# A change to a kernel

A Trainium2 kernel in Tile. Each change is traced through the code before it is run; then its result is given, and at the end why.

## The inputs

From the reference program:

~~~python
kernel_name = 'mk_decoder_preln_d1_seqx_r4_9ad3fe'
~~~

The reference program's inputs, by name, type and shape:

~~~text
x: float32 [16, 128, 256]
ctx_1024: float32 [16, 128, 256]
L0_attn_latent_w: float32 [256, 72]
L0_attn_latent_b: float32 [72]
L0_attn_Wd_w: float32 [16, 256, 72]
L0_attn_Wd_b: float32 [16, 72]
L0_attn_out_w: float32 [1152, 256]
L0_attn_out_b: float32 [256]
L0_xattn_w: float32 [1, 1, 256]
L0_xattn_u: float32 [1, 1, 256]
L0_ffn_router_w: float32 [8, 256]
L0_ffn_w_gate: float32 [8, 512, 256]
L0_ffn_w_up: float32 [8, 512, 256]
L0_ffn_w_down: float32 [8, 256, 512]
~~~

## The kernel

This version passes the check below.

~~~python
from contextlib import ExitStack
import concourse.bass as bass
import concourse.tile as tile
from concourse import mybir
from concourse.bass import ts
from concourse.masks import make_identity
from concourse._compat import with_exitstack
F32 = mybir.dt.float32
BF16 = mybir.dt.bfloat16
I32 = mybir.dt.int32
AF = mybir.ActivationFunctionType
ALU = mybir.AluOpType
AX = mybir.AxisListType
PSUM = bass.MemoryType.PSUM
DRAM = bass.MemoryType.DRAM
P = 128
B = 16
T = 128
N = B * T
C = 256
NC = C // P
H = 16
L = 72
E = 8
F = 512
NF = F // P
GB = 2
NG = B // GB
GT = GB * T
HG = 4
NHG = H // HG
NU = B * NHG
UG = GB * NHG
NP = H // 2
LB = P - L
LR = L - LB
RB = 4
EPS = 1e-5
JITTER2 = 0.02
NEG = -3.0e38
WU0 = NC * F
WD0 = 2 * NC * F
WE = 2 * NC * F + NF * C
AHEAD = 3
LW = 4
def sure(b):
    return (2 * b * T - E * (P - 1) + P - 1) // P
FIRST_B = (8, 12)
S1 = [sure(FIRST_B[0]), sure(FIRST_B[1]) - sure(FIRST_B[0])]
SF = sum(S1)
S3 = 8
assert SF + S3 <= sure(B)
S2 = (2 * N + E * (P - 1)) // P - SF - S3
NS = SF + S2 + S3
SKIP = 3
RARE = range(SF + S2 - SKIP, SF + S2)
ORDER = [j for j in range(NS) if j not in RARE]
SLOT0 = NU
TILES = [[0], [1], [2], [3], [NP], [4], [5, 6], [7]]
TILES_1 = [[], [], [0], [1], [2, 3], [NP, 4], [5, 6], [7]]
@with_exitstack
def decoder_kernel(
    ctx: ExitStack,
    tc: tile.TileContext,
    x: bass.AP,
    cx: bass.AP,
    latw: bass.AP,
    latb: bass.AP,
    latb_c: bass.AP,
    wq: bass.AP,
    bq: bass.AP,
    outw: bass.AP,
    outb: bass.AP,
    dec: bass.AP,
    bonus: bass.AP,
    rw: bass.AP,
    wg: bass.AP,
    wu: bass.AP,
    wd: bass.AP,
    out: bass.AP,
):
    nc = tc.nc
    const = ctx.enter_context(tc.tile_pool(name="const", bufs=1))
    xpool = ctx.enter_context(tc.tile_pool(name="xpool", bufs=7))
    small = ctx.enter_context(tc.tile_pool(name="small", bufs=4))
    rows_p = ctx.enter_context(tc.tile_pool(name="rows", bufs=2))
    xr_p = ctx.enter_context(tc.tile_pool(name="xr", bufs=AHEAD + 1))
    rp = ctx.enter_context(tc.tile_pool(name="rp", bufs=1))
    late = ctx.enter_context(tc.tile_pool(name="late", bufs=2))
    psum = ctx.enter_context(tc.tile_pool(name="psum", bufs=2, space=PSUM))
    dram = ctx.enter_context(tc.tile_pool(name="dram", bufs=1, space=DRAM))
    st = ctx.enter_context(ExitStack())
    gpool = ctx.enter_context(tc.tile_pool(name="gpool", bufs=2))
    wk = ctx.enter_context(tc.tile_pool(name="wk", bufs=2))
    wpool = st.enter_context(tc.tile_pool(name="wpool", bufs=1))
    qpool = st.enter_context(tc.tile_pool(name="qpool", bufs=5))
    xn2 = dram.tile([N, C], F32, tag="xn2", name="xn2")
    lists = dram.tile([E * N + P, LW], I32, tag="lists", name="lists")
    acc = dram.tile([N + P, C], F32, tag="acc", name="acc")
    out2 = out.rearrange("b t c -> (b t) c")
    ctx.enter_context(tc.manual_schedule())
    def bank(tag, name, bufs=2):
        return psum.tile([P, 512], F32, tag=tag, name=name, bufs=bufs)
    xs, cxs = {}, {}
    def load_x(b):
        xt = xpool.tile([P, C], F32, tag="x", name=f"x_{b}")
        nc.sync.dma_start(xt, x[b])
        xs[b] = xt
    def load_ctx(b):
        t = late.tile([P, NC, T], F32, tag="cx", name=f"cx_{b}", bufs=2)
        nc.sync.dma_start(t, cx[b])
        cxs[b] = t
    load_x(0)
    xs[1] = xpool.tile([P, C], F32, tag="x", name="x_1")
    nc.scalar.dma_start(xs[1], x[1])
    latw_sb = const.tile([P, NC, L], F32, tag="latw", name="latw_sb")
    nc.scalar.dma_start(latw_sb, latw)
    bq_sb = const.tile([P, NP + 1], F32, tag="bq", name="bq_sb")
    bq2 = bq.rearrange("l (i o) -> l i o", o=2)
    nc.scalar.dma_start(bq_sb[0:L, 0:NP], bq2[:, :, 0])
    nc.scalar.dma_start(bq_sb[L:P, 0:NP], bq2[0:LB, :, 1])
    latb_c_sb = const.tile([L, 1], F32, tag="latbc", name="latb_c_sb")
    nc.scalar.dma_start(latb_c_sb, latb_c)
    nc.scalar.dma_start(
        bq_sb[:, NP : NP + 1], bq[LB:L].rearrange("r (i o) -> (r i) o", o=2)[:, 1:2]
    )
    wq_sb = wpool.tile([P, NC, NP, 2 * L], F32, tag="wq", name="wq_sb")
    for u in range(2):
        for c in range(NC):
            nc.sync.dma_start(
                wq_sb[:, c, ts(u, HG)],
                wq[:, c, ts(u, 2 * HG)].rearrange("p (i o) l -> p i (o l)", o=2),
            )
    for b in range(GB, 2 * GB):
        load_x(b)
    dec_sb = const.tile([P, NC], F32, tag="dec", name="dec_sb")
    nc.sync.dma_start(dec_sb, dec)
    u_sb = const.tile([P, NC], F32, tag="u", name="u_sb")
    nc.sync.dma_start(u_sb, bonus)
    load_ctx(0)
    outb_sb = const.tile([P, C], F32, tag="outb", name="outb_sb")
    nc.sync.dma_start(outb_sb, outb.to_broadcast([P, C]))
    rw_sb = const.tile([P, NC, E], F32, tag="rw", name="rw_sb")
    nc.sync.dma_start(rw_sb, rw)
    outw_sb = const.tile([P, NP + 1, C], F32, tag="outw", name="outw_sb")
    def load_outw():
        outw2 = outw.rearrange("l (i o) c -> l i o c", o=2)
        nc.sync.dma_start(outw_sb[0:L, 0:NP, :], outw2[:, :, 0, :])
        nc.sync.dma_start(outw_sb[L:P, 0:NP, :], outw2[0:LB, :, 1, :])
        nc.sync.dma_start(
            outw_sb[:, NP, :], outw[LB:L].rearrange("r (i o) c -> (r i) o c", o=2)[:, 1, :]
        )
    ident = const.tile([P, P], F32, tag="ident", name="ident")
    make_identity(nc, ident)
    mhalf = const.tile([P, GB], F32, tag="mhalf", name="mhalf")
    nc.gpsimd.memset(mhalf, -0.5)
    rev = const.tile([P, E], F32, tag="rev", name="rev")
    eid = const.tile([P, E], F32, tag="eid", name="eid")
    ebase = const.tile([P, E], F32, tag="ebase", name="ebase")
    before = const.tile([P, P], F32, tag="before", name="before")
    ones = const.tile([P, P], F32, tag="ones", name="ones")
    iotas = const.tile([P, max(*S1, S2, S3)], F32, tag="iotas", name="iotas")
    seg = const.tile([P, E], F32, tag="seg", name="seg")
    taken = const.tile([P, E], F32, tag="taken", name="taken")
    ewt = const.tile([P, NC, 2, T], F32, tag="ewt", name="ewt")
    ew = const.tile([P, NC], F32, tag="ew", name="ew")
    identb = wpool.tile([P, P], BF16, tag="identb", name="identb")
    maskb = wpool.tile([P, HG, T], BF16, tag="maskb", name="maskb")
    QL = N // P
    blank = const.tile([P, QL, LW], I32, tag="blank", name="blank")
    def masks():
        nc.gpsimd.tensor_copy(identb, ident)
        nc.gpsimd.memset(maskb, 0.0)
        nc.gpsimd.affine_select(
            out=maskb,
            in_=maskb,
            compare_op=ALU.is_ge,
            fill=NEG,
            base=0,
            pattern=[[0, HG], [-1, T]],
            channel_multiplier=1,
        )
    def decays():
        nc.scalar.activation(ew, dec_sb, AF.Exp)
        nc.gpsimd.memset(ewt, 1.0)
        nc.gpsimd.memset(ewt[:, :, :, 0:1], 0.0)
        nc.gpsimd.memset(ewt[:, :, :, T - 1 : T], 0.0)
        for c in range(NC):
            nc.gpsimd.tensor_scalar_mul(ewt[:, c], ewt[:, c], ew[:, c : c + 1])
    def constants():
        for t, step, base in ((rev, -1, E), (eid, 1, 0), (ebase, N, 0)):
            nc.gpsimd.iota(
                t,
                pattern=[[step, E]],
                base=base,
                channel_multiplier=0,
                allow_small_or_imprecise_dtypes=True,
            )
        nc.gpsimd.memset(before, 1.0)
        nc.gpsimd.affine_select(
            out=before,
            in_=before,
            compare_op=ALU.is_gt,
            fill=0.0,
            base=0,
            pattern=[[1, P]],
            channel_multiplier=-1,
        )
        nc.gpsimd.memset(ones, 1.0)
        nc.gpsimd.iota(
            iotas,
            pattern=[[1, max(*S1, S2, S3)]],
            base=0,
            channel_multiplier=0,
            allow_small_or_imprecise_dtypes=True,
        )
        nc.gpsimd.memset(seg, 1.0)
        nc.gpsimd.memset(taken, 0.0)
        nc.gpsimd.memset(blank, 0)
        place = blank[:, :, 1]
        nc.gpsimd.iota(place, pattern=[[1, QL]], base=0, channel_multiplier=QL)
        nc.vector.tensor_single_scalar(place, place, P - 1, ALU.bitwise_and)
        nc.vector.tensor_single_scalar(place, place, N, ALU.bitwise_or)
    def blanks():
        for e in range(E):
            nc.sync.dma_start(lists[ts(e, N), :].rearrange("(p q) w -> p q w", p=P), blank)
        nc.sync.dma_start(
            lists[E * N : E * N + P, :].rearrange("(p q) w -> p q w", q=QL), blank[0 : P // QL]
        )
    wall = const.tile([P, E, WE], F32, tag="wall", name="wall")
    def load_expert(e, k):
        if k == 0:
            nc.sync.dma_start(wall[:, e, 0:WU0], wg[e].rearrange("p c f -> p (c f)"))
        if k == 1:
            nc.sync.dma_start(wall[:, e, WU0:WD0], wu[e].rearrange("p c f -> p (c f)"))
        if k == 2:
            nc.sync.dma_start(wall[:, e, WD0:WE], wd[e].rearrange("p f c -> p (f c)"))
    def rstd_of(var, n, name):
        nc.vector.tensor_scalar_add(var, var, EPS)
        rs = small.tile([P, GB], F32, tag="rs", name=f"rs_{name}")
        nc.gpsimd.tensor_tensor(rs[:, :n], var, mhalf[:, :n], ALU.pow)
        return rs
    def stats(mv, src, name):
        bn = small.tile([P, 6], F32, tag="bn", name=f"bn_{name}")
        nc.vector.bn_stats(bn, src)
        nc.vector.bn_aggr(mv, bn)
    mva, rsa, xns, pxns, xnT, kvT, kvN, q, qrest = {}, {}, {}, {}, {}, {}, {}, {}, {}
    def group_stats(g):
        mva[g] = small.tile([P, GB, 2], F32, tag="mv4", name=f"mv4_{g}", bufs=2)
        for i in range(GB):
            stats(mva[g][:, i, :], xs[g * GB + i], f"a{g}_{i}")
        rsa[g] = rstd_of(mva[g][:, :, 1], GB, f"a{g}")
    def less_mean(mean, rs, n, name):
        nb = small.tile([P, GB], F32, tag="nb", name=f"nb_{name}")
        nc.vector.scalar_tensor_tensor(nb[:, :n], mean, -1.0, rs[:, :n], ALU.mult, ALU.mult)
        return nb
    def group_norm(g):
        mv, rs = mva.pop(g), rsa.pop(g)
        xns[g] = []
        nb = less_mean(mv[:, :, 0], rs, GB, f"a{g}") if g else None
        for i in range(GB):
            xt = xs[g * GB + i]
            xn = wk.tile([P, C], F32, tag="xn", name=f"xn_{g}_{i}")
            if g:
                nc.scalar.activation(
                    xn, xt, AF.Identity, bias=nb[:, i : i + 1], scale=rs[:, i : i + 1]
                )
            else:
                nc.vector.tensor_scalar(
                    xn, xt, mv[:, i, 0:1], rs[:, i : i + 1], ALU.subtract, ALU.mult
                )
            xns[g].append(xn)
    def group_bias(g):
        for i in range(GB):
            xt = xs[g * GB + i]
            nc.gpsimd.tensor_add(xt, xt, outb_sb)
    def group_turn(g):
        pxns[g] = bank("t", f"pxn_{g}").rearrange("p (i c t) -> p i c t", i=GB, c=NC)
        for i, xn in enumerate(xns.pop(g)):
            for c in range(NC):
                nc.tensor.transpose(pxns[g][:, i, c, :], xn[:, ts(c, P)], ident)
    def group_turned(g):
        nT = gpool.tile([P, NC, GT], F32, tag="xnT", name=f"xnT_{g}")
        nc.vector.tensor_copy(
            nT.rearrange("p c (i t) -> p i c t", i=GB), pxns.pop(g)
        )
        xnT[g] = nT
    pks = {}
    def group_latents(g):
        pk = bank("mm", f"pk_{g}")
        for c in range(NC):
            nc.tensor.matmul(
                pk[:L, :GT],
                latw_sb[:, c, :],
                xnT[g][:, c, :],
                start=(c == 0),
                stop=(c == NC - 1),
            )
        pks[g] = pk
    def group_latents_out(g):
        kT = gpool.tile([L, GT], F32, tag="kvT", name=f"kvT_{g}")
        nc.vector.tensor_scalar_add(kT, pks.pop(g)[:L, :GT], latb_c_sb)
        kvT[g] = kT
    def group_values(g):
        pn = bank("t", f"pn_{g}")
        for i in range(GB):
            nc.tensor.transpose(pn[:, ts(i, L)], kvT[g][:, ts(i, T)], ident[:L, :L])
        pks[g] = pn
    def group_values_out(g):
        kN = gpool.tile([P, GB * L], F32, tag="kvN", name=f"kvN_{g}")
        nc.vector.tensor_copy(kN, pks.pop(g)[:, : GB * L])
        kvN[g] = kN
    wqr_sb = wpool.tile([P, NC, LR, NP], F32, tag="wqr", name="wqr_sb")
    def query_tile(g, i):
        u, j = divmod(i, HG)
        if i == NP:
            qrest[g] = qpool.tile([P, GT], F32, tag="qr", name=f"qr_{g}", bufs=1)
            to = qrest[g]
            w = wqr_sb.rearrange("p c r i -> p c (r i)")
        else:
            if j == 0:
                q[g, 2 * u] = qpool.tile([P, HG, GT], F32, tag="q", name=f"q_{g}_{2 * u}")
            to = q[g, 2 * u][:, j, :]
            w = wq_sb[:, :, i, 0:P]
        pq = bank("mm", f"pq_{g}_{i}")
        for c in range(NC):
            nc.tensor.matmul(
                pq[:, :GT], w[:, c, :], xnT[g][:, c, :], start=(c == 0), stop=(c == NC - 1)
            )
        return pq, to
    def query_tile_out(g, i, pq, to):
        nc.scalar.activation(to, pq[:, :GT], AF.Identity, bias=bq_sb[:, i : i + 1], scale=0.25)
    qds = {}
    def rest_queries(g):
        qds[g] = dram.tile([P, GT], F32, tag="qd", name=f"qd_{g}", bufs=2)
        nc.sync.dma_start(qds[g], qrest[g])
    def odd_queries(g, u):
        qb = qpool.tile([L, HG, GT], F32, tag="q", name=f"q_{g}_{2 * u + 1}")
        nc.sync.dma_start(qb[0:LB], q[g, 2 * u][L:P])
        if g == 0:
            for j in range(HG):
                nc.sync.dma_start(qb[LB:L, j, :], qrest[g][u * HG + j : P : NP, :])
        else:
            qd = qds[g].rearrange("(r i) t -> r i t", i=NP)
            nc.sync.dma_start(qb[LB:L], qd[:, ts(u, HG), :])
        q[g, 2 * u + 1] = qb
    pss, probs, sums_of, pts, aTs, pys, yP, yds, pos = {}, {}, {}, {}, {}, {}, {}, {}, {}
    def scores(b, hg):
        g, i = divmod(b, GB)
        ps = bank("s", f"ps_{b}_{hg}").rearrange("p (j t) -> p j t", j=HG)
        nc.tensor.matmul(ps, identb, maskb, start=True, stop=False)
        for j in range(HG):
            nc.tensor.matmul(
                ps[:, j, :],
                q[g, hg][0:L, j, ts(i, T)],
                kvT[g][:, ts(i, T)],
                start=False,
                stop=(j == HG - 1),
            )
        pss[b, hg] = ps
    def maxima(b, hg):
        ps = pss[b, hg]
        nm = small.tile([P, HG], F32, tag="nm", name=f"nm_{b}_{hg}")
        nc.vector.tensor_reduce(nm, ps, AX.X, ALU.max, negate=True)
        sums_of[b, hg] = nm
    def exps(b, hg):
        ps, nm = pss.pop((b, hg)), sums_of[b, hg]
        pr = wk.tile([P, HG, T], F32, tag="pr", name=f"pr_{b}_{hg}", bufs=3)
        sums = small.tile([P, HG], F32, tag="sums", name=f"sums_{b}_{hg}")
        for j in range(HG):
            nc.scalar.activation(
                pr[:, j, :],
                ps[:, j, :],
                AF.Exp,
                bias=nm[:, j : j + 1],
                accum_out=sums[:, j : j + 1],
            )
        probs[b, hg], sums_of[b, hg] = pr, sums
    def normalize(b, hg):
        pr, sums = probs[b, hg], sums_of.pop((b, hg))
        rsum = small.tile([P, HG], F32, tag="rsum", name=f"rsum_{b}_{hg}")
        nc.vector.reciprocal(rsum, sums)
        nc.gpsimd.tensor_mul(pr, pr, rsum.unsqueeze(2).to_broadcast([P, HG, T]))
    def turn_probs(b, hg):
        pt = bank("t", f"pt_{b}_{hg}").rearrange("p (j t) -> p j t", j=HG)
        pr = probs.pop((b, hg))
        for j in range(HG):
            nc.tensor.transpose(pt[:, j, :], pr[:, j, :], ident)
        aT = wk.tile([P, HG, T], F32, tag="aT", name=f"aT_{b}_{hg}")
        nc.scalar.copy(aT, pt)
        aTs[b, hg] = aT
    def values(b, hg):
        g, i = divmod(b, GB)
        py = bank("y", f"py_{b}_{hg}", bufs=1).rearrange("p (j t) -> p j t", j=HG)
        nc.tensor.matmul(
            py[:L], kvN[g][:, ts(i, L)], aTs.pop((b, hg)), start=True, stop=True
        )
        pys[b, hg] = py
    def values_out(b, hg):
        py = pys.pop((b, hg))
        if hg == 0:
            yP[b] = late.tile([P, NP + 1, T], F32, tag="yP", name=f"yP_{b}")
            yds[b] = dram.tile([LR, NP, T], F32, tag="yd", name=f"yd_{b}", bufs=2)
        yp, u = yP[b], hg // 2
        if hg % 2 == 0:
            nc.scalar.copy(yp[0:L, ts(u, HG), :], py[:L])
        else:
            yb = late.tile([L, HG, T], F32, tag="yB", name=f"yB_{b}_{hg}", bufs=2)
            nc.scalar.copy(yb, py[:L])
            nc.sync.dma_start(yp[L:P, ts(u, HG), :], yb[0:LB])
            nc.sync.dma_start(yds[b][:, ts(u, HG), :], yb[LB:L])
    def rest_values(b):
        nc.sync.dma_start(yP[b][:, NP, :], yds.pop(b).rearrange("r i t -> (r i) t"))
    def project(b, tiles):
        if 0 in tiles:
            pos[b] = bank("o", f"po_{b}", bufs=1)
        for i in tiles:
            nc.tensor.matmul(
                pos[b][:, :C], yP[b][:, i, :], outw_sb[:, i, :], start=(i == 0), stop=(i == NP)
            )
    kvs, ss, bws, mvb, rsb, en, pws, mvc, rsc, rows = {}, {}, {}, {}, {}, {}, {}, {}, {}, {}
    def wkv_exps(b):
        v = cxs.pop(b)
        kv = late.tile([P, NC, 2, T], F32, tag="kv", name=f"kv_{b}", bufs=1)
        s = late.tile([P, NC, 2, T], F32, tag="S", name=f"S_{b}", bufs=2)
        nc.scalar.activation(kv[:, :, 1, :], v, AF.Exp)
        for c in range(NC):
            nc.scalar.activation(s[:, c, 1, :], v[:, c, :], AF.Exp, bias=u_sb[:, c : c + 1])
        nc.gpsimd.tensor_mul(kv[:, :, 0, :], kv[:, :, 1, :], v)
        nc.gpsimd.tensor_mul(s[:, :, 0, :], s[:, :, 1, :], v)
        kvs[b], ss[b] = kv, s
    decay = ewt.rearrange("p c a t -> p (c a t)")
    def wkv_back(b):
        bw = late.tile([P, NC * 2, T], F32, tag="bw", name=f"bw_{b}", bufs=1)
        nc.vector.tensor_tensor_scan(
            bw.rearrange("p r t -> p (r t)")[:, ::-1],
            decay[:, ::-1],
            kvs[b].rearrange("p c a t -> p (c a t)")[:, ::-1],
            0.0,
            ALU.mult,
            ALU.add,
        )
        bws[b] = bw
    def wkv_back_add(b):
        s, bw = ss[b].rearrange("p c a t -> p (c a) t"), bws.pop(b)
        nc.gpsimd.tensor_add(s[:, :, 0 : T - 1], s[:, :, 0 : T - 1], bw[:, :, 1:T])
    def wkv_forth(b):
        kv = kvs[b].rearrange("p c a t -> p (c a t)")
        nc.vector.tensor_tensor_scan(kv, decay, kv, 0.0, ALU.mult, ALU.add)
    def wkv_forth_add(b):
        s, kv = ss[b].rearrange("p c a t -> p (c a) t"), kvs.pop(b)
        fw = kv.rearrange("p c a t -> p (c a) t")
        nc.gpsimd.tensor_add(s[:, :, 1:T], s[:, :, 1:T], fw[:, :, 0 : T - 1])
    def residual(b):
        xt = xs[b]
        yP.pop(b)
        nc.vector.tensor_add(xt, pos.pop(b)[:, :C], xt)
        mvb[b] = small.tile([P, 2], F32, tag="mvb", name=f"mvb_{b}")
        stats(mvb[b], xt, f"b{b}")
        rsb[b] = rstd_of(mvb[b][:, 1:2], 1, f"b{b}")
    def receptance(b):
        t = small.tile([P, 2], F32, tag="nr", name=f"nr_{b}")
        nc.vector.tensor_scalar_mul(t[:, 0:1], rsb.pop(b)[:, 0:1], -1.0)
        nc.vector.scalar_tensor_tensor(
            t[:, 1:2], mvb.pop(b)[:, 0:1], -1.0, t[:, 0:1], ALU.mult, ALU.mult
        )
        rsb[b] = t
    def receptance_exp(b):
        t = rsb.pop(b)
        en[b] = late.tile([P, C], F32, tag="r", name=f"r_{b}", bufs=2)
        nc.scalar.activation(en[b], xs[b], AF.Exp, bias=t[:, 1:2], scale=t[:, 0:1])
    def wkv_turn(b):
        s = ss.pop(b)
        pw = bank("t", f"pw_{b}").rearrange("p (a c t) -> p a c t", a=2, c=NC)
        for a in (1, 0):
            for c in range(NC):
                nc.tensor.transpose(pw[:, a, c, :], s[:, c, a, :], ident)
        pws[b] = pw.rearrange("p a c t -> p a (c t)")
    def mix_1(b):
        nc.vector.scalar_tensor_tensor(en[b], en[b], 1.0, pws[b][:, 1, :], ALU.add, ALU.mult)
    def mix_2(b):
        r = en.pop(b)
        nc.vector.reciprocal(r, r)
        nc.vector.tensor_mul(r, pws.pop(b)[:, 0, :], r)
        nc.gpsimd.tensor_add(xs[b], xs[b], r)
    def store_sum(b):
        nc.sync.dma_start(acc[ts(b, T), :], xs[b])
    def mix_stats(b):
        mvc[b] = small.tile([P, 2], F32, tag="mvc", name=f"mvc_{b}")
        stats(mvc[b], xs[b], f"c{b}")
        rsc[b] = rstd_of(mvc[b][:, 1:2], 1, f"c{b}")
    def mix_shift(b):
        mvc[b] = less_mean(mvc[b][:, 0:1], rsc[b], 1, f"c{b}")
    def mix_row(b):
        n2 = rows_p.tile([P, C], F32, tag="row", name=f"row_{b}")
        nc.scalar.activation(
            n2, xs.pop(b), AF.Identity, bias=mvc.pop(b)[:, 0:1], scale=rsc.pop(b)[:, 0:1]
        )
        rows[b] = n2
    def store_row(b):
        nc.sync.dma_start(xn2[ts(b, T), :], rows.pop(b))
    lg, x2Ts, routes = {}, {}, {}
    def logits_turn(b):
        n2 = rows[b]
        pt = bank("t", f"px2_{b}")
        for c in range(NC):
            nc.tensor.transpose(pt[:, ts(c, T)], n2[:, ts(c, P)], ident)
        x2Ts[b] = pt
    def logits_turned(b):
        x2T = late.tile([P, NC, T], F32, tag="x2T", name=f"x2T_{b}", bufs=1)
        nc.vector.tensor_copy(x2T, x2Ts.pop(b)[:, : NC * T].rearrange("p (c t) -> p c t", c=NC))
        x2Ts[b] = x2T
    def logits(b):
        x2T = x2Ts.pop(b)
        pl = bank("mm", f"pl_{b}")
        for c in range(NC):
            nc.tensor.matmul(
                pl[:, :E], x2T[:, c, :], rw_sb[:, c, :], start=(c == 0), stop=(c == NC - 1)
            )
        x2Ts[b] = pl
    def pair(name, r):
        return small.tile([P, RB, 2, E], F32, tag=name, name=f"{name}_{r}", bufs=1)
    def logits_out(b):
        r, k = divmod(b, RB)
        if k == 0:
            lg[r] = pair("src", r)
        nc.vector.tensor_copy(lg[r][:, k, 0, :], x2Ts.pop(b)[:, :E])
    def route(r):
        src = lg.pop(r)
        logits = src[:, :, 0, :]
        def tok(name):
            return small.tile([P, RB, 2], F32, tag=name, name=f"{name}_{r}", bufs=1)
        def over(t):
            return t.unsqueeze(2).to_broadcast([P, RB, E])
        revb = rev.unsqueeze(1).to_broadcast([P, RB, E])
        oh, d, kp = pair("oh", r), pair("d", r), pair("kp", r)
        m, first, g = tok("m"), tok("first"), tok("g")
        ab = small.tile([P, RB, E], F32, tag="ab", name=f"ab_{r}", bufs=1)
        nc.vector.scalar_tensor_tensor(ab, logits, -1.0, logits, ALU.mult, ALU.max)
        for n in range(2):
            s, o = src[:, :, n, :], oh[:, :, n, :]
            nc.vector.tensor_reduce(m[:, :, n], s, AX.X, ALU.max)
            nc.vector.tensor_tensor(o, s, over(m[:, :, n]), ALU.is_equal)
            nc.vector.tensor_mul(o, o, revb)
            nc.vector.tensor_reduce(first[:, :, n], o, AX.X, ALU.max)
            nc.vector.tensor_tensor(o, o, over(first[:, :, n]), ALU.is_equal)
            if n == 0:
                nc.vector.scalar_tensor_tensor(src[:, :, 1, :], o, NEG, s, ALU.mult, ALU.add)
            yield
        sel = small.tile([P, RB, E], F32, tag="sel", name=f"sel_{r}", bufs=1)
        nc.vector.tensor_add(sel, oh[:, :, 0, :], oh[:, :, 1, :])
        for n in range(2):
            nc.vector.tensor_sub(d[:, :, n, :], over(m[:, :, n]), src[:, :, n, :])
            nc.vector.tensor_tensor(kp[:, :, n, :], ab, over(m[:, :, n]), ALU.max)
        nc.vector.scalar_tensor_tensor(kp, kp, JITTER2, d, ALU.mult, ALU.is_ge)
        nc.scalar.activation(d, d, AF.Exp, scale=-1.0)
        yield
        pf = bank("mm", f"pf_{r}")[:, 0 : RB * E].rearrange("p (r e) -> p r e", e=E)
        nc.tensor.matmul(pf, before, sel, start=True, stop=False)
        for k in range(1, RB):
            nc.tensor.matmul(pf[:, k:RB, :], ones, sel[:, 0 : RB - k, :], start=False, stop=False)
        nc.tensor.matmul(
            pf, ones, taken.unsqueeze(1).to_broadcast([P, RB, E]), start=False, stop=True
        )
        nc.vector.tensor_mul(d, d, kp)
        nc.vector.tensor_reduce(g, d, AX.X, ALU.add)
        nc.vector.reciprocal(g, g)
        entry = small.tile([P, RB, 2, LW], I32, tag="entry", name=f"entry_{r}", bufs=1)
        nc.gpsimd.memset(entry[:, :, :, 3], 0)
        for w in range(2):
            nc.gpsimd.iota(
                entry[:, :, :, w],
                pattern=[[T, RB], [0, 2]],
                base=r * RB * T,
                channel_multiplier=1,
            )
        nc.gpsimd.tensor_copy(entry[:, :, :, 2].bitcast(F32), g)
        yield
        pos = small.tile([P, RB, E], F32, tag="pos", name=f"pos_{r}", bufs=1)
        nc.vector.tensor_tensor(
            pos, pf, ebase.unsqueeze(1).to_broadcast([P, RB, E]), ALU.add
        )
        for n in range(2):
            nc.vector.tensor_mul(d[:, :, n, :], oh[:, :, n, :], pos)
        placef = tok("placef")
        nc.vector.tensor_reduce(placef, d, AX.X, ALU.add)
        place = small.tile([P, RB, 2], I32, tag="place", name=f"place_{r}", bufs=1)
        nc.vector.tensor_copy(place, placef)
        new = small.tile([P, E], F32, tag="new", name=f"new_{r}", bufs=1)
        nc.vector.tensor_reduce(new, sel.rearrange("p r e -> p e r"), AX.X, ALU.add)
        nc.vector.tensor_add(taken, taken, new)
        yield
        for k in range(RB):
            for n in range(2):
                i = nc.gpsimd.indirect_dma_start(
                    out=lists,
                    out_offset=bass.IndirectOffsetOnAxis(ap=place[:, k, n : n + 1], axis=0),
                    in_=entry[:, k, n, :],
                    in_offset=None,
                )
                tc.declare_no_dep(i.ins, group="places", reason="entries of their own")
                tc.add_to_no_dep_group("places", i.ins)
                nc.gpsimd.memset(pad, 0.0)
                yield
    pad = const.tile([P, 1], F32, tag="pad", name="pad")
    def counts(name):
        pc = bank("mm", f"pc{name}")
        nc.tensor.matmul(pc[:, 0:E], ones, taken, start=True, stop=True)
        c = rp.tile([P, E], F32, tag=f"cnt{name}", name=f"cnt{name}")
        nc.vector.tensor_copy(c, pc[:, 0:E])
        return c
    def whole(c, add, name):
        f = rp.tile([P, E], F32, tag=f"wf{name}", name=f"wf{name}")
        nc.vector.tensor_scalar_add(f, c, float(add))
        i = rp.tile([P, E], I32, tag=f"wi{name}", name=f"wi{name}")
        nc.vector.tensor_copy(i, f)
        nc.vector.tensor_single_scalar(i, i, 7, ALU.logical_shift_right)
        nc.vector.tensor_copy(f, i)
        return f
    def table(slots, sizes, skip, name, rows=N):
        cum = rp.tile([P, E], F32, tag=f"cum{name}", name=f"cum{name}")
        nc.vector.tensor_tensor_scan(cum, seg, sizes, 0.0, ALU.mult, ALU.add)
        lead = rp.tile([P, E], F32, tag=f"lead{name}", name=f"lead{name}")
        nc.vector.tensor_sub(lead, cum, sizes)
        if skip is not None:
            nc.vector.tensor_sub(lead, lead, skip)
        io = iotas[:, 0:slots]
        past = rp.tile([P, slots, E], F32, tag="past", name=f"past{name}")
        nc.vector.tensor_tensor(
            past,
            io.unsqueeze(2).to_broadcast([P, slots, E]),
            cum.unsqueeze(1).to_broadcast([P, slots, E]),
            ALU.is_ge,
        )
        yield
        ex = rp.tile([P, slots], F32, tag=f"ex{name}", name=f"ex{name}")
        nc.vector.tensor_reduce(ex, past, AX.X, ALU.add)
        nc.vector.tensor_tensor(
            past,
            ex.unsqueeze(2).to_broadcast([P, slots, E]),
            eid.unsqueeze(1).to_broadcast([P, slots, E]),
            ALU.is_equal,
        )
        yield
        nc.vector.tensor_mul(past, past, lead.unsqueeze(1).to_broadcast([P, slots, E]))
        at = rp.tile([P, slots], F32, tag=f"at{name}", name=f"at{name}")
        nc.vector.tensor_reduce(at, past, AX.X, ALU.add)
        nc.vector.tensor_sub(at, io, at)
        nc.vector.tensor_scalar_mul(at, at, float(P))
        nc.vector.scalar_tensor_tensor(at, ex, float(N), at, ALU.mult, ALU.add)
        yield
        nc.vector.tensor_scalar_min(at, at, float(E * N))
        nc.vector.tensor_scalar_min(ex, ex, float(E - 1))
        ints = rp.tile([P, 2, slots], I32, tag=f"ints{name}", name=f"ints{name}")
        nc.vector.tensor_copy(ints[:, 0, :], ex)
        nc.vector.tensor_copy(ints[:, 1, :], at)
        used = rp.tile([P, 1], I32, tag=f"used{name}", name=f"used{name}")
        nc.vector.tensor_copy(used, cum[:, E - 1 : E])
        tables.append(
            {
                "ex": ints[0:1, 0, :],
                "at": ints[0:1, 1, :],
                "n": slots,
                "used": used[0:1, :],
                "rows": rows,
                "listed": 0,
            }
        )
    def share(sizes, most, name):
        cum = rp.tile([P, E], F32, tag=f"sc{name}", name=f"sc{name}")
        nc.vector.tensor_tensor_scan(cum, seg, sizes, 0.0, ALU.mult, ALU.add)
        nc.vector.tensor_scalar_min(cum, cum, float(most))
        took = rp.tile([P, E], F32, tag=f"took{name}", name=f"took{name}")
        nc.vector.tensor_copy(took[:, 0:1], cum[:, 0:1])
        nc.vector.tensor_sub(took[:, 1:E], cum[:, 1:E], cum[:, 0 : E - 1])
        return took
    slots, xrs, entries, took, tables = [], {}, {}, [], []
    def load_values(t, what, j, k, engine, high, into):
        m = min(1 if what == "ex" and j in RARE else 4, t["n"] - k)
        _, vals = nc.values_load_multi_w_load_instructions(
            t[what][:, k : k + m],
            engines=[engine],
            min_val=0,
            max_val=high,
            skip_runtime_bounds_check_because="the table is clipped",
        )
        for n in range(m):
            into[j + n] = vals[n]
    starts = {}
    def list_slots(n):
        for _ in range(n):
            t = tables[0]
            k, j = t["listed"], len(slots)
            if k % 4 == 0:
                load_values(t, "at", j, k, mybir.EngineType.SP, E * N, starts)
            slots.append((t, k))
            e = small.tile([P, LW], I32, tag="en", name=f"en_{j}", bufs=NS)
            nc.sync.dma_start(e, lists[bass.ds(starts.pop(j), P), :])
            entries[j] = e
            t["listed"] += 1
            if t["listed"] == t["n"]:
                tables.pop(0)
    def first_table(i):
        name = str(i)
        sizes = whole(counts(name), 0, name)
        yield
        skip = took[0] if i else None
        if i:
            nc.vector.tensor_sub(sizes, sizes, skip)
        took.append(share(sizes, S1[i], name))
        yield
        yield from table(S1[i], sizes, skip, name, FIRST_B[i] * T)
        if i:
            nc.vector.tensor_add(took[0], took[0], took.pop())
    def last_table():
        cnt = counts("2")
        full = whole(cnt, 0, "3")
        nc.vector.tensor_sub(full, full, took[0])
        yield
        last = share(full, S3, "3")
        both = rp.tile([P, E], F32, tag="both", name="both")
        nc.vector.tensor_add(both, took[0], last)
        took.append(last)
        yield
        left = whole(cnt, P - 1, "2")
        nc.vector.tensor_sub(left, left, both)
        yield from table(S2, left, both, "2")
    making = {}
    def table_part(name, make, *args):
        if name not in making:
            making[name] = make(*args)
        next(making[name], None)
    def very_last():
        return table(S3, took[1], took[0], "3")
    def fetch(j):
        t, k = slots[j]
        xr = xr_p.tile([P, C], F32, tag="xr", name=f"xr_{j}")
        nc.gpsimd.indirect_dma_start(
            out=xr,
            out_offset=None,
            in_=xn2[0 : t["rows"], :],
            in_offset=bass.IndirectOffsetOnAxis(ap=entries[j][:, 0:1], axis=0),
        )
        xrs[j] = xr
    hpools, xTs, hTs, regs, useds, brought = [], {}, {}, {}, [], {}
    experts = {mybir.EngineType.Activation: {}, mybir.EngineType.DVE: {}}
    def bring(j):
        t, k = slots[j]
        to = []
        for n, (engine, copy) in enumerate(zip(experts, (nc.scalar.copy, nc.vector.tensor_copy))):
            into = experts[engine]
            if k % 4 == 0 or j in RARE:
                load_values(t, "ex", j, k, engine, E - 1, into)
            w = hpools[0].tile([P, WU0], F32, tag=f"w{n}", name=f"w{n}_{j}")
            copy(w, wall[:, bass.ds(into.pop(j), 1), n * WU0 : (n + 1) * WU0].rearrange("p o w -> p (o w)"))
            to.append(w)
        brought[j] = to
    def turn(j):
        xr = xrs.pop(j)
        pt = bank("t", f"pxr_{j}")
        for c in range(NC):
            nc.tensor.transpose(pt[:, ts(c, P)], xr[:, ts(c, P)], ident)
        xT = hpools[0].tile([P, NC, P], F32, tag="xT", name=f"xT_{j}")
        nc.vector.tensor_copy(xT, pt[:, : NC * P].rearrange("p (c t) -> p c t", c=NC))
        xTs[j] = xT
    def if_used(j, work):
        t, k = slots[j]
        if not useds:
            _, v = nc.values_load_multi_w_load_instructions(
                t["used"],
                engines=[
                    mybir.EngineType.PE,
                    mybir.EngineType.Activation,
                    mybir.EngineType.DVE,
                    mybir.EngineType.Pool,
                    mybir.EngineType.SP,
                ],
                min_val=0,
                max_val=S2,
                skip_runtime_bounds_check_because="no more than all",
            )
            useds.append(v[0])
        with tc.If(useds[0] > k):
            work(j)
    def up(j):
        t, k = slots[j]
        if k % 4 == 0 or j in RARE:
            load_values(t, "ex", j, k, mybir.EngineType.PE, E - 1, regs)
        xT, ws = xTs.pop(j), brought.pop(j)
        pg = bank("s", f"pg_{j}")
        pu = bank("y" if j < 4 else "yo"[j % 2], f"pu_{j}", bufs=1)
        def products():
            for o, w in zip((pg, pu), ws):
                for f in range(NF):
                    for c in range(NC):
                        nc.tensor.matmul(
                            o[:, ts(f, P)],
                            w[:, c * F + f * P : c * F + (f + 1) * P],
                            xT[:, c, :],
                            start=(c == 0),
                            stop=(c == NC - 1),
                        )
        products()
        sl = hpools[0].tile([P, F], F32, tag="sl", name=f"sl_{j}")
        nc.scalar.activation(sl, pg, AF.Silu)
        hT = hpools[0].tile([P, NF, P], F32, tag="hT", name=f"hT_{j}")
        nc.vector.tensor_mul(hT, sl.rearrange("p (f t) -> p f t", f=NF), pu.rearrange("p (f t) -> p f t", f=NF))
        hTs[j] = hT
    def down(j):
        e = regs.pop(j)
        hT = hTs.pop(j)
        pd = bank("mm", f"pd_{j}")
        def products():
            for f in range(NF):
                nc.tensor.matmul(
                    pd[:, :C],
                    hT[:, f, :],
                    wall[:, bass.ds(e, 1), WD0 + f * C : WD0 + (f + 1) * C],
                    start=(f == 0),
                    stop=(f == NF - 1),
                )
        products()
        en = entries.pop(j)
        y = hpools[0].tile([P, C], F32, tag="y", name=f"y_{j}", bufs=3)
        nc.vector.tensor_scalar_mul(y, pd[:, :C], en[:, 2:3].bitcast(F32))
        if j == SF + S2:
            nc.sync.dma_start(out2, acc[0:N, :])
        def add():
            nc.gpsimd.indirect_dma_start(
                out=acc if j < SF + S2 else out2,
                out_offset=bass.IndirectOffsetOnAxis(ap=en[:, 1:2], axis=0),
                in_=y,
                in_offset=None,
                compute_op=ALU.add,
            )
        add()
    plan = {}
    def at(step, place, fn, *args):
        plan.setdefault((step, place), []).append((fn, args))
    def run(step, place):
        for fn, args in plan.pop((step, place), []):
            fn(*args)
    def route_part(r):
        if r not in routes:
            routes[r] = route(r)
        next(routes[r], None)
    for g in range(1, NG):
        z = UG * (g - 1)
        if g == 1:
            at(0, "B", group_stats, g)
            at(0, "C", group_norm, g)
            at(1, "B", group_turn, g)
            at(1, "C", group_turned, g)
            at(2, "A", group_latents, g)
            at(2, "B", group_latents_out, g)
            at(3, "C", group_values, g)
            at(4, "A", group_values_out, g)
            at(3, "A", group_bias, g)
        else:
            for i in range(GB):
                at(z - UG + 2 + i, "pre", load_x, g * GB + i)
            at(z - 3, "C", group_stats, g)
            at(z - 2, "C", group_norm, g)
            at(z - 1, "A", group_bias, g)
            at(z - 1, "C", group_turn, g)
            at(z, "pre", group_turned, g)
            at(z, "B", group_latents, g)
            at(z, "C", group_latents_out, g)
            at(z + 1, "C", group_values, g)
            at(z + 2, "A", group_values_out, g)
    at(1, "A", group_bias, 0)
    at(5, "A", blanks)
    usual = {
        "residual": (8, "pre"),
        "receptance": (8, "B"),
        "wkv_turn": (8, "B"),
        "receptance_exp": (8, "C"),
        "mix_1": (9, "A"),
        "mix_2": (9, "B"),
        "mix_stats": (10, "B"),
        "store_sum": (10, "C"),
        "mix_shift": (11, "pre"),
        "mix_row": (11, "A"),
        "logits_turn": (11, "C"),
        "logits_turned": (12, "A"),
        "store_row": (12, "A"),
        "logits": (12, "B"),
        "logits_out": (12, "C"),
    }
    last = {
        "residual": (7, "B"),
        "receptance": (7, "C"),
        "receptance_exp": (8, "A"),
        "wkv_turn": (8, "B"),
        "mix_1": (8, "C"),
        "mix_2": (8, "C"),
        "mix_stats": (9, "B"),
        "store_sum": (9, "C"),
        "mix_shift": (9, "C"),
        "mix_row": (10, "A"),
        "logits_turn": (10, "B"),
        "logits_turned": (10, "C"),
        "store_row": (10, "C"),
        "logits": (11, "B"),
        "logits_out": (11, "C"),
    }
    last_but_one = dict(usual)
    usual.update(
        {
            "mix_1": (9, "B"),
            "mix_shift": (11, "B"),
            "mix_row": (11, "C"),
            "logits_turn": (12, "A"),
            "logits_turned": (12, "B"),
            "logits": (12, "C"),
            "logits_out": (13, "A"),
        }
    )
    for name in ("wkv_turn", "mix_1", "mix_2"):
        last_but_one[name] = (9, "B")
    for name in ("logits_turn", "logits_turned"):
        last_but_one[name] = (11, "B")
    stages = {
        "residual": residual,
        "receptance": receptance,
        "receptance_exp": receptance_exp,
        "wkv_turn": wkv_turn,
        "mix_1": mix_1,
        "mix_2": mix_2,
        "mix_stats": mix_stats,
        "store_sum": store_sum,
        "mix_shift": mix_shift,
        "mix_row": mix_row,
        "logits_turn": logits_turn,
        "logits_turned": logits_turned,
        "store_row": store_row,
        "logits": logits,
        "logits_out": logits_out,
    }
    for b in range(B):
        s = NHG * b
        if b + 1 < B:
            at(s + 2, "pre", load_ctx, b + 1)
        at(s + 1, "C", wkv_exps, b)
        at(s + 2, "B", wkv_back, b)
        at(s + 3, "A", wkv_back_add, b)
        at(s + 4, "B", wkv_forth, b)
        at(s + 5, "A", wkv_forth_add, b)
        at(s + 5, "B", project, b, (0, 1))
        at(s + 6, "B", project, b, (2, 3))
        at(s + 6, "C", rest_values, b)
        at(s + 7, "B", project, b, (4, 5))
        at(s + 7, "C" if b < B - 1 else "B", project, b, (6, 7, NP))
        for name, (step, place) in {B - 2: last_but_one, B - 1: last}.get(b, usual).items():
            at(s + step, place, stages[name], b)
        if b < E:
            for k in range(3):
                at(s + 11 + k, "C", load_expert, b, k)
        if b % RB == RB - 1:
            r = b // RB
            parts = ((13, "B"), (13, "C"), (14, "B"), (15, "B"), (15, "C"))
            if b == B - 1:
                parts = ((12, "B"), (12, "C"), (13, "B"), (14, "B"), (14, "C"))
            for step, place in parts:
                at(s + step, place, route_part, r)
            for k in range(2 * RB):
                if b < B - 1:
                    at(s + 16 + k, "A", route_part, r)
                else:
                    at(s + 15 + k // 4, "AC"[k // 2 % 2], route_part, r)
        if b + 1 in FIRST_B:
            i = FIRST_B.index(b + 1)
            for k in range(6):
                at(s + 18 + k, "C", table_part, i, first_table, i)
            for k in range(0, S1[i], 2):
                at(s + 24 + k // 2, "C", list_slots, min(2, S1[i] - k))
        if b == B - 1:
            for k in range(7):
                at(s + 15 + k // 3, "ABC"[k % 3], table_part, "2", last_table)
            for k in range(0, S2, 4):
                at(s + 17 + k // 4, "C", list_slots, min(4, S2 - k))
            for k in range(4):
                at(s + 20 + k, "B", table_part, "3", very_last)
            for k in range(0, S3, 4):
                at(s + 24 + k // 4, "C", list_slots, min(4, S3 - k))
    for j in range(AHEAD):
        at(SLOT0 - 2 + (j + 1) // 2, "A", fetch, j)
    masks()
    group_stats(0)
    group_norm(0)
    group_turn(0)
    group_turned(0)
    decays()
    group_latents(0)
    nc.vector.tensor_scalar_mul(bq_sb, bq_sb, 0.25)
    group_latents_out(0)
    constants()
    for i in range(HG):
        query_tile_out(0, i, *query_tile(0, i))
    nc.gpsimd.tensor_copy(wqr_sb, wq_sb[:, :, :, P : 2 * L].rearrange("p c i r -> p c r i"))
    group_values(0)
    group_values_out(0)
    def first_rest():
        query_tile_out(0, NP, *query_tile(0, NP))
        odd_queries(0, 0)
        load_outw()
    at(0, "pre", first_rest)
    late_tiles = {0: [4, 5], 1: [6, 7]}
    def ahead(n, what):
        if n < len(ORDER):
            what(ORDER[n])
    def whole_slot(j):
        fetch(j)
        bring(j)
        turn(j)
        up(j)
        down(j)
    for s in range(SLOT0 + len(ORDER) + 1):
        j = s - SLOT0
        unit = divmod(s, NHG)
        past = divmod(s - 2, NHG)
        if s < NU:
            scores(*unit)
        if 1 <= s < NU + 1:
            normalize(*divmod(s - 1, NHG))
        run(s, "pre")
        if 2 <= s < NU + 2:
            turn_probs(*past)
        run(s, "A")
        if s < NU:
            maxima(*unit)
            exps(*unit)
        g, i = divmod(s, UG)
        tiles = [(0, t) for t in late_tiles.get(s, [])]
        if g + 1 < NG:
            tiles += [(g + 1, t) for t in (TILES_1 if g == 0 else TILES)[i]]
        made = [(n, t, *query_tile(n, t)) for n, t in tiles[:2]]
        run(s, "B")
        if 2 <= s < NU + 2:
            values(*past)
            values_out(*past)
        for n, t, pq, to in made:
            query_tile_out(n, t, pq, to)
        for n, t in tiles[2:]:
            query_tile_out(n, t, *query_tile(n, t))
        for n, t in tiles:
            if t == NP:
                rest_queries(n)
            if t == 5 and n:
                odd_queries(n, 0)
            if t == 7:
                odd_queries(n, 1)
        if j == 0:
            st.close()
            hpools.append(ctx.enter_context(tc.tile_pool(name="hp", bufs=2)))
            bring(0)
            turn(0)
        if j >= 0:
            ahead(j + AHEAD, fetch)
            ahead(j + 1, bring)
            ahead(j, up)
        run(s, "C")
        if j >= 0:
            ahead(j + 1, turn)
            if j >= 1:
                down(ORDER[j - 1])
        if j == SF + S2 - SKIP:
            for r in RARE:
                if_used(r, whole_slot)
    assert not plan and len(slots) == NS
def _laid_out(a):
    n = "L0_attn_"
    def rows(w, k):
        return w.reshape(k, P, -1).transpose(1, 0, 2)
    wq = a[n + "Wd_w"].transpose(1, 0, 2)
    f = "L0_ffn_"
    return {
        "x": a["x"],
        "cx": a["ctx_1024"].reshape(B, T, NC, P).transpose(0, 3, 2, 1),
        "latw": rows(a[n + "latent_w"], NC),
        "latb": a[n + "latent_b"].reshape(1, L),
        "latb_c": a[n + "latent_b"].reshape(L, 1),
        "wq": wq.reshape(NC, P, H, L).transpose(1, 0, 2, 3),
        "bq": a[n + "Wd_b"].transpose(1, 0),
        "outw": a[n + "out_w"].reshape(H, L, C).transpose(1, 0, 2),
        "outb": a[n + "out_b"].reshape(1, C),
        "dec": a["L0_xattn_w"].reshape(NC, P).transpose(1, 0),
        "bonus": a["L0_xattn_u"].reshape(NC, P).transpose(1, 0),
        "rw": rows(a[f + "router_w"].transpose(1, 0), NC),
        "wg": a[f + "w_gate"].reshape(E, F, NC, P).transpose(0, 3, 2, 1),
        "wu": a[f + "w_up"].reshape(E, F, NC, P).transpose(0, 3, 2, 1),
        "wd": a[f + "w_down"].reshape(E, C, NF, P).transpose(0, 3, 2, 1),
    }
def kernel(**inputs):
    import numpy as _np
    import concourse.bacc as _bacc
    import concourse.tile as _tile
    from concourse import mybir as _mybir
    from concourse.bass_utils import run_bass_kernel_spmd as _run
    nc = _bacc.Bacc("TRN2", target_bir_lowering=False, num_devices=1)
    arrays, args = {}, []
    for name, a in _laid_out({k: _np.asarray(v) for k, v in inputs.items()}).items():
        a = _np.ascontiguousarray(a)
        arrays[f"in_{name}_dram"] = a
        args.append(
            nc.dram_tensor(
                f"in_{name}_dram", a.shape, _mybir.dt.from_np(a.dtype), kind="ExternalInput"
            ).ap()
        )
    args.append(nc.dram_tensor("out_0_dram", (B, T, C), F32, kind="ExternalOutput").ap())
    with _tile.TileContext(nc) as tc:
        decoder_kernel(tc, *args)
    r = _run(nc, [arrays], core_ids=[0])
    return r.results[0]["out_0_dram"]
~~~

## The check

Each version is built for the chip and then run in the instruction-level simulator with its race detector on. The run must end, and the outputs must be finite and agree with the reference within bounds. A version can fail by a data race, a semaphore race, a deadlock, NaN or inf, wrong values, a read of memory that it has not written, or a refusal by the build. The simulator fills memory that was never written with NaN and refuses most reads of bytes that still belong to an earlier tile. Tile gives a tile its slot at its first write; tiles of one tag take their slots in the order in which the code first writes them, while other ready work may be reordered; a deadlock over slots is found when the kernel is built.

## Change 1, to the kernel above

~~~diff
--- before.py
+++ after.py
@@ -48,12 +48,13 @@
 FIRST_B = (8, 12)
 S1 = [sure(FIRST_B[0]), sure(FIRST_B[1]) - sure(FIRST_B[0])]
 SF = sum(S1)
-S3 = 8
-assert SF + S3 <= sure(B)
-S2 = (2 * N + E * (P - 1)) // P - SF - S3
-NS = SF + S2 + S3
-SKIP = 3
-RARE = range(SF + S2 - SKIP, SF + S2)
+S2 = E
+S3 = sure(B) - SF
+S4 = 2 * N // P - SF - S3
+NS = SF + S2 + S4 + S3
+SKIP = S4 - 3
+OPEN = range(SF + S2, SF + S2 + S4)
+RARE = OPEN[S4 - SKIP :]
 ORDER = [j for j in range(NS) if j not in RARE]
 SLOT0 = NU
 TILES = [[0], [1], [2], [3], [NP], [4], [5, 6], [7]]
@@ -159,7 +160,7 @@
     ebase = const.tile([P, E], F32, tag="ebase", name="ebase")
     before = const.tile([P, P], F32, tag="before", name="before")
     ones = const.tile([P, P], F32, tag="ones", name="ones")
-    iotas = const.tile([P, max(*S1, S2, S3)], F32, tag="iotas", name="iotas")
+    iotas = const.tile([P, max(*S1, S2, S3, S4)], F32, tag="iotas", name="iotas")
     seg = const.tile([P, E], F32, tag="seg", name="seg")
     taken = const.tile([P, E], F32, tag="taken", name="taken")
     ewt = const.tile([P, NC, 2, T], F32, tag="ewt", name="ewt")
@@ -209,7 +210,7 @@
         nc.gpsimd.memset(ones, 1.0)
         nc.gpsimd.iota(
             iotas,
-            pattern=[[1, max(*S1, S2, S3)]],
+            pattern=[[1, max(*S1, S2, S3, S4)]],
             base=0,
             channel_multiplier=0,
             allow_small_or_imprecise_dtypes=True,
@@ -715,16 +716,22 @@
     def last_table():
         cnt = counts("2")
         full = whole(cnt, 0, "3")
+        yield
+        left = whole(cnt, P - 1, "2")
+        nc.vector.tensor_sub(left, left, full)
+        fulls.append(full)
+        yield from table(S2, left, full, "2")
+    def open_table():
+        full = fulls.pop()
         nc.vector.tensor_sub(full, full, took[0])
-        yield
         last = share(full, S3, "3")
         both = rp.tile([P, E], F32, tag="both", name="both")
         nc.vector.tensor_add(both, took[0], last)
         took.append(last)
         yield
-        left = whole(cnt, P - 1, "2")
-        nc.vector.tensor_sub(left, left, both)
-        yield from table(S2, left, both, "2")
+        nc.vector.tensor_sub(full, full, last)
+        yield from table(S4, full, both, "4")
+    fulls = []
     making = {}
     def table_part(name, make, *args):
         if name not in making:
@@ -763,7 +770,7 @@
         xT = hpools[0].tile([P, NC, P], F32, tag="xT", name=f"xT_{j}")
         nc.vector.tensor_copy(xT, pt[:, : NC * P].rearrange("p (c t) -> p c t", c=NC))
         xTs[j] = xT
-    def if_used(j, work):
+    def used(j):
         t, k = slots[j]
         if not useds:
             _, v = nc.values_load_multi_w_load_instructions(
@@ -776,12 +783,11 @@
                     mybir.EngineType.SP,
                 ],
                 min_val=0,
-                max_val=S2,
+                max_val=S4,
                 skip_runtime_bounds_check_because="no more than all",
             )
             useds.append(v[0])
-        with tc.If(useds[0] > k):
-            work(j)
+        return useds[0] > k
     def up(j):
         t, k = slots[j]
         if k % 4 == 0 or j in RARE:
@@ -833,7 +839,11 @@
                 in_offset=None,
                 compute_op=ALU.add,
             )
-        add()
+        if j in OPEN and j not in RARE:
+            with tc.If(used(j)):
+                add()
+        else:
+            add()
     plan = {}
     def at(step, place, fn, *args):
         plan.setdefault((step, place), []).append((fn, args))
@@ -979,10 +989,13 @@
                 at(s + 15 + k // 3, "ABC"[k % 3], table_part, "2", last_table)
             for k in range(0, S2, 4):
                 at(s + 17 + k // 4, "C", list_slots, min(4, S2 - k))
+            for k in range(6):
+                at(s + 18 + k, "C", table_part, "4", open_table)
             for k in range(4):
-                at(s + 20 + k, "B", table_part, "3", very_last)
-            for k in range(0, S3, 4):
-                at(s + 24 + k // 4, "C", list_slots, min(4, S3 - k))
+                at(s + 24 + k, "C", table_part, "3", very_last)
+            for n, step in ((S4, s + 24), (S3, s + 28)):
+                for k in range(0, n, 4):
+                    at(step + k // 4, "C", list_slots, min(4, n - k))
     for j in range(AHEAD):
         at(SLOT0 - 2 + (j + 1) // 2, "A", fetch, j)
     masks()
@@ -1064,9 +1077,11 @@
             ahead(j + 1, turn)
             if j >= 1:
                 down(ORDER[j - 1])
-        if j == SF + S2 - SKIP:
-            for r in RARE:
-                if_used(r, whole_slot)
+        if j == RARE[0]:
+            with tc.If(used(RARE[0])):
+                for r in RARE:
+                    with tc.If(used(r)):
+                        whole_slot(r)
     assert not plan and len(slots) == NS
 def _laid_out(a):
     n = "L0_attn_"
~~~

### Trace

1. Hunks in order.
- Constants: the slot ranges are re-cut, with S2, S3, S4, SKIP, OPEN and RARE redefined.
- `iotas`: width becomes the max including S4, in both the tile and the iota pattern.
- `last_table` now builds only the partial tiles. A new `open_table` builds the surplus full tiles, using a `fulls` list and `rp` tags suffixed "4".
- `if_used` becomes `used`, which returns a condition; its `max_val` is S4.
- `down`: the add is put under `tc.If` for open slots that are not rare.
- Plan: steps for "4", "3" and the two listings.
- Loop tail: the rare slots sit in one outer If with nested Ifs.

2. Numbers. `sure(b) = (256b - 889)//128` gives 9, 17 and 25 for b = 8, 12 and 16. So S1 = [9, 8], SF = 17, S2 = 8, S3 = 8, S4 = 32 - 25 = 7 and NS = 40. SKIP = 4, OPEN = 25..31, RARE = 28..31. ORDER holds 0..27 and 32..39, 36 entries, as many as before (39 - 3). Slots 17..24 are partial tiles, 25..31 surplus full tiles, 32..39 certain full tiles.

3. Are these ranges large enough? At most one partial tile per expert gives 8, which is S2. The sum of floors is at most 32, so the surplus is at most 7. The sum is at least (4096 - 1016)/128, rounded up to 25, so the surplus is never negative and S3 always fills. `max_val=S4` holds.

4. Table arithmetic. In `last_table`, `left` is ceil minus floor and `skip` is `full`. In `table`, `lead = cum - sizes - skip`, so the tile number is `full`, the partial tile. Unused slots get `ex = 8`, no `eid` matches, and `at` is at least E*N, which is clipped to E*N: the blank rows. `open_table` subtracts `took[0]`, shares out 8, subtracts `last` and skips `both`. Table "3" starts at `took[0]`, of size `took[1]`. Together they cover floor tiles once each.

5. Is `full` altered while table "2" still needs it? The skip is read only in `nc.vector.tensor_sub(lead, lead, skip)`, in the second part. The in-place subtraction comes in `open_table`, later on the same engine, and Tile tracks that dependency. Tags wf3 and wf2 differ, so no slot is shared.

6. Generator timing, b = 15, s = 60. `last_table` has four yields, so its parts are 75A, 75B, 75C, 76A, and the append falls at 76B. `fulls.append` is at 75B. Listings at 77C and 78C create slots 17..24. `open_table` pops at 78C and appends its table at 82C. It is listed at 84C (four) and 85C (three). `very_last` is first called at 84C, when `took[1]` exists because `open_table` appended it at 78C; `first_table(1)` had popped its own entry. Three yields put its append at 87C, and listings at 88C and 89C make slots 32..39. `tables[0]` is the intended table each time. The loop reaches s = 100, so the plan empties and 17+8+7+8 = 40 satisfies the assertion.

7. Are slots listed before use? fetch(17) is at j = 14, s = 78, after 77C. fetch(21) is at s = 82, after 78C. fetch(25) is at s = 86, after 84C. ORDER[28] = 32 is fetched at j = 25, s = 89, after 88C; 36 at s = 93, after 89C. Rare slots run at s = 92, listed by 85C. The last scatter is emitted at 76C, before the first of these list reads at 77C, and `lists` is a tracked DRAM tile.

8. Register batches. bring(25) and up(25) at k = 0 load four values, covering 25..28. Slot 28 is rare, so `k % 4 == 0 or j in RARE` loads it again within the If and overwrites the dictionary entry. 29..31 load one each. 32 and 36 have k = 0 and 4. Every `pop` finds its key, and no value loaded in a branch is used outside it.

9. Destinations. `out=acc if j < SF + S2` now splits at 25, and `if j == SF + S2` issues the copy acc to out2 in down(25). Partial tiles carry rows N and above, which exist in `acc`, and all of them are below 25. Full tiles contain only real tokens. Could an unused open slot scatter past out2? Its blank entries name rows from N up, out of bounds, but 25..27 are under `with tc.If(used(j))` and 28..31 under their own Ifs. The copy stands outside any If, so it always runs, and rare slots come after it: j = 28 follows down(25) at j = 26.

10. Is that copy ordered with the adds? The Trainium skill's DMA page says an accumulate reads and later writes its destination, and that only the completion semaphore orders two DMAs. The adds and copy touch `acc` and `out2` through APs that Tile tracks, and Tile generates the waits, including for instructions in an If. Each add inside an If follows the previous one by the same tensor dependency, so tokens with two experts lose no addition.

11. `used`: `useds` is filled first in down(25), outside every If, since `used(j)` is evaluated before the `with` is entered. Slot 25 belongs to table "4", so the register holds the surplus count. The later k = 3..6 compare with the right table. The local `used` within `table` is a separate name.

12. Slots in the rare block at j = 28. Already done are up(32), bring(33), turn(33) and fetch(35). xr holds 34 and 35 of four. w0, w1 and xT hold 33 in one of two; hT holds 32 in one of two. Each rare slot takes the other and finishes before the next. The fourth one repeats what the third needs. PSUM tags "s", "t", "mm" have two; "y" and "o" alternate, and `pu_32` is consumed before.

13. Nesting of Ifs. An inner If for r = 28 repeats the outer condition harmlessly. Tile provides a loop built as a cascade of nested ifs, so nesting has a documented form. `y`, written outside an If and read inside, is released after its accessor.

14. Space at 32-byte rounding. New "4" tags add 32*5 + 64 = 224 bytes, and one more `en` adds 32. `past` falls from 448 to 288, ex2 and at2 drop 32 each, ints2 drops 64: 288 saved against 256 added. SBUF does not grow.

15. Weighing. No fault was followed to a failure. The riskiest new access is the add of unused open slots to `out2`, which would leave its bounds; `if j in OPEN and j not in RARE:` with its If closes it. Residual doubt lies with the builder's treatment of a nested If. The forecast is a pass.

Verdict before the run: it passes the check (chance of passing: 80 in 100).

### Result

The version deadlocked.

~~~text
DeadlockException: Deadlock detected!
Tile xr_28_6100 (needed by I-6098, BassTileConditionalBlock from kernel.py::1081) is waiting for a slot of tag 'xr' of pool 'xr' (bufs=4); only 2 of that tag's slots are held (by xr_34_5979, xr_35_6043), but this control-flow block can't start until as many are free as its body uses.
If the tiles on a line above must be live at the same time, raise bufs= for their tag or give some of them another tag.
  line 1126, in kernel: with _tile.TileContext(nc) as tc:
~~~

## Trying a fix

The message says that a conditional block cannot start: it needs a slot of tag `xr` for `xr_28`, of the 4 (`AHEAD + 1`) two are held by `xr_34` and `xr_35`, and a block starts only when as many are free as its body uses. At j = 28, `fetch` has run up to `ORDER[31]`, which is 35. One `whole_slot` uses one `xr` tile, so the two free slots would do. The added `with tc.If(used(RARE[0])):` makes all four rare slots, 28 to 31, one body with four `xr` tiles. Tiles 34 and 35 are turned only after it. Step 12 counted slot by slot inside that block. A repair must make each rare slot a block of its own. More `xr` buffers would leave `w0`, `xT` and `hT`, with one of two held, likely to block next.

~~~diff
--- before.py
+++ after.py
@@ -1079,8 +1079,7 @@
                 down(ORDER[j - 1])
         if j == RARE[0]:
-            with tc.If(used(RARE[0])):
-                for r in RARE:
-                    with tc.If(used(r)):
-                        whole_slot(r)
+            for r in RARE:
+                with tc.If(used(r)):
+                    whole_slot(r)
     assert not plan and len(slots) == NS
 def _laid_out(a):
~~~

Each block now asks for one `xr` while two are free, and one each of `w0`, `w1`, `xT` and `hT` while one is free. The kernel before the change ran its rare slots this way, at the same j = 28. The Ifs in `down` allocate no tile. No space is added, and `useds` is filled earlier, in `down(25)`. The remaining risk is a fault in those Ifs or in the new tables that the deadlock hid. Chance of passing: 85 in 100.

The patched version passed the check.

The pass confirms that one block per rare slot starts with two `xr` slots free. It cures the fault; the patched version was not run on a chip. Given up is the single outer test that skipped all four slots at once. Slot ranges, tables and the guarded add in `down` are kept. That `w0`, `xT` and `hT` would block next was a guess, and no run tested it. That a repair must make each rare slot a block of its own was too strong: the message also offers more `bufs`, and raising them for every tag that is short was not tried.

## Why change 1 failed

The deciding rule is in the message: a block's slots have to be free before it starts, so short lifetimes that follow one another inside the body do not help; a peak of one would have fitted. Under this kernel's `tc.manual_schedule()`, slots whose readers are written after the block cannot free it. Before the change, `if_used(r, whole_slot)` opened one If per rare slot, which kept each body to one `xr` tile.

On a chip. The build stops while the instructions are being ordered, so no program exists and nothing reaches a chip.

The trace in hindsight. Step 12 went wrong. It counted correctly that `xr` held 34 and 35 of four, then relied on "Each rare slot takes the other and finishes before the next", as if the block could start on one free slot used again and again, as straight-line code can. Tile schedules an If body as a discrete unit, and by the message the block waits for its slots before it starts. The figure to set against the two free slots was the body's four `fetch` calls, to be read from `for r in RARE:` inside the outer If.

The same reasoning was used there for `w0`, `w1`, `xT` and `hT`, with two slots each and one held. They were likely short as well, but the message names only `xr` (not run). The PSUM sentence of that step has the same gap: the body makes four tiles each of "s", "t" and "mm" against two slots, and two each of "y" and "o" against one. That they alternate does not settle whether a block that waits for its slots can start (inferred, not run).

Step 13 visited the nesting and asked whether nested Ifs are permitted, not what the enlarged block has to hold. The slot ranges of step 2 and the generator timing of step 6 hold.

To carry over. When several pieces of work are gathered under one Tile If, count for each tag all the tiles that the whole body makes, not the most that live at once, against the slots free at its start, leaving out, under `tc.manual_schedule()`, any slot whose last reader is written after the block. For a tag of which the body makes more tiles than `bufs`, these runs decide nothing.
